# A change to a kernel

A Trainium2 kernel in raw Bass. Each change is traced through the code before it is run; then its result is given, and at the end why.

## The inputs

From the reference program:

~~~python
kernel_name = 'mk_xattn_ffn_d2_seqx_r8_96eee0'
~~~

The reference program's inputs, by name, type and shape:

~~~text
x: float32 [8, 256, 128]
ctx_1024: float32 [8, 256, 128]
itok_BxS_8_8191: int32 [8, 256]
itok_BxS2_1_8191: int32 [8, 256]
mask_BxSxS2_if1: int32 [8, 256, 256]
L0_xattn_wq_w: float32 [128, 128]
L0_xattn_wq_b: float32 [128]
L0_xattn_wk_w: float32 [128, 128]
L0_xattn_wk_b: float32 [128]
L0_xattn_wv_w: float32 [128, 128]
L0_xattn_wv_b: float32 [128]
L0_xattn_wo_w: float32 [128, 128]
L0_xattn_wo_b: float32 [128]
L0_ffn_Wg: float32 [128, 8]
L0_ffn_bg: float32 [8]
L0_ffn_W1: float32 [8, 128, 512]
L0_ffn_b1: float32 [8, 512]
L0_ffn_W2: float32 [8, 512, 128]
L0_ffn_b2: float32 [8, 128]
L1_xattn_W_q: float32 [128, 128]
L1_xattn_W_k: float32 [128, 128]
L1_xattn_W_v: float32 [128, 128]
L1_xattn_W_o: float32 [128, 128]
L1_ffn_W_fc: float32 [512, 128]
L1_ffn_W_proj: float32 [128, 512]
~~~

## The kernel

This version passes the check below. Parts that the changes do not touch are left out, as marked.

~~~python
from contextlib import ExitStack
import numpy as np
import concourse.bass as bass
from concourse import mybir
F32 = mybir.dt.float32
F16 = mybir.dt.float16
BF16 = mybir.dt.bfloat16
I32 = mybir.dt.int32
U32 = mybir.dt.uint32
ALU = mybir.AluOpType
ACT = mybir.ActivationFunctionType
AX = mybir.AxisListType
P = 128
B, S, D, H = 8, 256, 128, 16
DH = D // H
QT = S // P
NT = B * QT
HG = 4
NG = H // HG
NE, HID = 8, 512
# ... lines 21 to 24 left out
W_CHUNK = W_BLOCKS // B
SLOT_TILES = NT + NE - 1
QK = 16.0
SC = QK * QK
MROW = 64.0
WS = 64.0
XT_BUFS, X_BUFS, H_BUFS, HF_BUFS, Y_BUFS = 4, 3, 4, 3, 3
PARTS = 3
KB = 32
KS = KB // 4
NBUF = 3
MASKED = -1e30
def constants():
    eye = np.eye(P, dtype=np.float32)
    before = np.triu(np.ones((P, P), np.float32), 1)
    rows = np.zeros((P, 3), np.float32)
    for r in range(P):
        rows[r, 0] = MROW if r % 4 == 3 and r % KB // 4 < PARTS else 0.0
        rows[r, 1] = MROW if r < KB and PARTS <= r % KS < 2 * PARTS else 0.0
# ... lines 44 to 55 stand in the diff
    names = ["ctx_loaded", "norm_own", "xvar", "xrstd", "xn_ready", "xnT_done", "xnT_copied",
             "q_done", "q_copied", "k_done", "k_copied", "v_done", "v_copied", "q_hi", "q_lo",
             "k_hi", "k_lo", "k_rep", "q_tile", "p1_done", "max_done", "m_parts", "own",
             "mT_done", "mT_copied", "m_rows", "p2_done", "exp_done", "pv_done", "o_copied", "ot_done",
             "ot_norm", "o_rc", "aT_done", "aT_copied", "op_done", "x_added"]
    ly = {n: sem(f"L{index}_{n}") for n in names}
    ly.update(index=index, bias=index == 0, position=index == 1)
    if ly["position"]:
        ly["k_pos"] = sem(f"L{index}_k_pos")
    else:
        ly["x_biased"] = sem(f"L{index}_x_biased")
        ly["vb_turned"], ly["ob_made"] = sem(f"L{index}_vb_turned"), sem(f"L{index}_ob_made")
    return ly
def build(nc, t, out):
    with ExitStack() as ctx:
        def sb(name, shape, dt=F32):
            return ctx.enter_context(nc.sbuf_tensor(name, shape, dt))
        def psum(name, shape, dt=F32):
            return ctx.enter_context(nc.psum_tensor(name, shape, dt))
        def sem(name):
            return ctx.enter_context(nc.semaphore(name))
        X = sb("X", [P, NT + QT, D])
# ... lines 78 to 80 left out
        W = {}
# ... lines 82 to 89 left out
        xn = [sb(f"xn{i}", [P, QT, D]) for i in range(2)]
# ... lines 91 to 103 left out
        q_const = sb("q_const", [KB, NG, S], F16)
# ... lines 105 to 107 left out
        mparts = [sb(f"mparts{i}", [P, 2, QT, HG, KS, 2], F16) for i in range(2)]
        mT = [sb(f"mT{i}", [2 * KB, S], F16) for i in range(2)]
        Pt = [sb(f"Pt{i}", [P, HG, QT * S]) for i in range(NG)]
        Osb = [sb(f"Osb{i}", [P, NG, S]) for i in range(2)]
        rc = sb("rc", [P, QT, H])
        rsum = sb("rsum", [P, QT, H])
        attn = sb("attn", [P, QT, D])
        aT = sb("aT", [P, S])
        S1 = [psum(f"S1_{i}", [P, QT, S]) for i in range(2)]
        S2 = [psum(f"S2_{i}", [P, 2, QT, S]) for i in range(2)]
        M = [psum(f"M{i}", [P, 512]) for i in range(2)]
        M16 = [m[:, :].bitcast(F16) for m in M]
        O_BANK = (1, 0, 1, 1)
        pos_i = sb("pos_i", [P, S], I32)
        pos_f = sb("pos_f", [P, S])
        slope = sb("slope", [P, 1])
        pos_r = sb("pos_r", [P, S])
# ... lines 125 to 141 stand in the diff
        b1c = sb("b1c", [P, HC, NE])
        braw = sb("braw", [P, NE * D // P])
        brest = sb("brest", [P, NE * D // P])
        bparts = sb("bparts", [P, PARTS, NE * D // P], F16)
        b2rows = sb("b2rows", [P, NE * D], F16)
        ones16 = sb("ones16", [P, P], F16)
        wg = sb("wg", [P, NE])
        bg = sb("bg", [P, NE])
# ... lines 150 to 156 stand in the diff
        t1 = sb("t1", [P, NT, NE])
        t2 = sb("t2", [P, NT, NE])
        first = sb("first", [P, NT])
        gate = sb("gate", [P, NT])
# ... lines 161 to 164 left out
        cnt_i = sb("cnt_i", [P, NE], I32)
        cnt_s = sb("cnt_s", [P, NE], I32)
        ntile = sb("ntile", [P, NE])
        tend = sb("tend", [P, NE])
        tstart = sb("tstart", [P, NE])
        slotf = sb("slotf", [P, NT])
        slot = sb("slot", [P, NT], I32)
# ... lines 172 to 179 stand in the diff
        mv_all = sb("mv_all", [P, NT, 2])
        ve_all = sb("ve_all", [P, NT])
        rstd_all = sb("rstd_all", [P, NT])
        xt = [sb(f"xt{i}", [P, D]) for i in range(XT_BUFS)]
        x_t = [sb(f"x_t{i}", [P, P]) for i in range(X_BUFS)]
        w1_t = [sb(f"w1_t{i}", [P, HC, P]) for i in range(X_BUFS)]
        hf = [sb(f"hf{i}", [P, HID]) for i in range(HF_BUFS)]
# ... lines 187 to 195 stand in the diff
        wpr = sb("wpr", [P, HC, D])
        hr, h2 = ([Pt[n][:, 2 * i:2 * i + 2, :].rearrange("p a (k n) -> p (a k) n", k=QT) for i in range(2)]
                  for n in range(2))
        mem = [Pt[2 + i][:, :, :].rearrange("p i (k n) -> p (i k) n", n=S) for i in range(2)]
        spike = [sb(f"spike{i}", [P, STEPS, S], F16) for i in range(2)]
# ... lines 201 to 203 left out
        fin = [sb(f"fin{i}", [P, QT, D]) for i in range(2)]
        ff = {n: sem(f"ff_{n}") for n in ("norm_own", "var", "rstd", "xn", "xT", "xTc", "h", "relu", "sq", "y",
                                          "yc", "mem", "above", "spike", "count", "out", "stored0", "stored1")}
        block = ctx.enter_context(nc.Block())
        def slots_loop(eng, slot_fn):
            for s in range(-3, B + 1):
# ... lines 210 to 212 left out
        def exists(s, d):
            return s is None or 0 <= s + d < B
        def attention_on_tensor(pe, ly, masked, ffn=None):
            def rows_of(h):
                return slice(KB * (h % HG), KB * (h % HG) + KB)
            def p1(b, h, q):
                mm = pe.matmul(S1[h % 2][:, q, :], Qt[b % NBUF][rows_of(h), h // HG, q * P:(q + 1) * P],
                               Kt[b % NBUF][rows_of(h), h // HG, :], start=True, stop=not masked)
                if masked:
                    mm = pe.matmul(S1[h % 2][:, q, :], eye_bf[:, :], mask_bias[:, b * QT + q, :], start=False, stop=True)
                return mm
            def p2(b, pair, hh, k):
                h = 2 * (pair ^ 1) + hh
                mm = pe.matmul(S2[pair % 2][:, hh, k, :], Kt[b % NBUF][rows_of(h), h // HG, k * P:(k + 1) * P],
                               Qt[b % NBUF][rows_of(h), h // HG, :], start=True, stop=not masked)
                for q in range(QT if masked else 0):
                    mm = pe.matmul(S2[pair % 2][:, hh, k, q * P:(q + 1) * P],
# ... lines 230 to 257 left out
            def pv(b, par, g):
# ... lines 259 to 261 left out
                for k in range(QT):
                    for i in range(HG):
                        mm = pe.matmul(M[O_BANK[g]][32 * i:32 * i + 32, 0:S], Vt[par][:, k, HG * g + i, :],
                                       Pt[g][:, i, k * S:(k + 1) * S], start=(k == 0), stop=(k == QT - 1))
                mm.then_inc(ly["pv_done"], 1)
            def m_turn(b, par, half, bank):
                pe.wait_ge(ly["m_parts"], 2 * b + half + 1)
                for q in range(QT):
                    mm = pe.transpose(M16[bank][0:2 * KB, q * P:(q + 1) * P],
                                      mparts[par][:, half, q, :, :, :].rearrange("p i k g -> p (i k g)"), eye16[:, :])
                mm.then_inc(ly["mT_done"], 1)
            def slot_fn(b, par, s):
                new, nxt, cur, old, older = (exists(s, d) for d in (2, 1, 0, -1, -2))
                par1 = 1 - par
                if s == -1 and ly["bias"]:
                    pe.wait_ge(loaded_x, 16 * N_LOADS_X)
                    pe.matmul(M[1][:, 0:D], vb[:, :], W["o", 0][:, :], start=True, stop=True).then_inc(ly["vb_turned"], 1)
# ... lines 279 to 281 left out
                if ffn and s == B:
                    pe.wait_ge(ly["exp_done"], 8 * B - 1)
# ... lines 284 to 290 left out
                if new:
# ... lines 292 to 302 left out
                    for q in range(QT):
                        mm = pe.transpose(M[0][:, q * P:(q + 1) * P], xn[par][:, q, :], eye[:, :])
                    mm.then_inc(ly["xnT_done"], 1)
# ... lines 306 to 328 left out
                if nxt:
# ... lines 330 to 333 left out
                    for k in range(QT):
                        mm = pe.matmul(M[0][:, k * D:(k + 1) * D], ctxT[par1][:, k * P:(k + 1) * P],
                                       W["v", ly["index"]][:, :], start=True, stop=True)
                    mm.then_inc(ly["v_done"], 1)
                if old:
                    pe.wait_ge(ly["o_copied"], 4 * b + 1 if cur else 4 * b)
                    used = eye[:, :].rearrange("p (i r) -> p i r", r=32)[:, :, 0:DH + 1]
                    for q in range(QT):
                        for g in range(NG):
                            n = (q * NG + g) * HG * (DH + 1)
                            mm = pe.matmul(M[1][:, n:n + HG * (DH + 1)], Osb[par1][:, g, q * P:(q + 1) * P], used,
                                           start=True, stop=True)
                    mm.then_inc(ly["ot_done"], 1)
                gate = s == B and ly["bias"]
# ... lines 348 to 362 left out
                if old:
                    pe.wait_ge(ly["ot_norm"], b)
                    for q in range(QT):
                        mm = pe.transpose(M[1][:, q * P:(q + 1) * P], attn[:, q, :], eye[:, :])
                    mm.then_inc(ly["aT_done"], 1)
# ... lines 368 to 370 left out
                if old:
# ... lines 372 to 376 left out
                    for q in range(QT):
                        mm = pe.matmul(M[0][:, q * D:(q + 1) * D], aT[:, q * P:(q + 1) * P], W["o", ly["index"]][:, :],
                                       start=True, stop=True)
                    mm.then_inc(ly["op_done"], 1)
# ... lines 381 to 403 left out
        def attention_on_scalar(act, ly, ffn=None):
            def o_copy(b, par, g):
                act.wait_ge(ly["pv_done"], 4 * b + g + 1)
                act.activation(Osb[par][:, g, :], M[O_BANK[g]][:, 0:S], ACT.Identity,
                               bias=rows[:, 2:3] if ly["position"] else 0.0).then_inc(ly["o_copied"], 1)
            def slot_fn(b, par, s):
                new, nxt, cur, old, older = (exists(s, d) for d in (2, 1, 0, -1, -2))
                def exp(i):
                    if not cur:
                        return
                    if i % 2 == 0 and old:
                        act.wait_ge(ly["pv_done"], 4 * b - 3 + i // 2)
                    act.wait_ge(ly["p2_done"], 8 * b + i + 1)
                    j = 1 - i % 2
                    act.activation(Pt[i // 2][:, 2 * j:2 * j + 2, :].rearrange("p a n -> p (a n)"),
                                   S2[i % 2][:, :, :, :].rearrange("p a k n -> p (a k n)"), ACT.Exp,
                                   scale=1.0 / SC).then_inc(ly["exp_done"], 1)
# ... lines 421 to 438 left out
                if new:
# ... lines 440 to 442 left out
                    act.activation(qf[:, :], M[0][:, 0:S], ACT.Identity, bias=qkbs[:, 0:1] if ly["bias"] else 0.0,
                                   scale=QK / float(np.sqrt(DH))).then_inc(ly["q_copied"], 1)
# ... lines 445 to 464 left out
                gate = s == B and ly["bias"]
# ... lines 466 to 481 left out
        def norm_stats(v, b, own, var, applied=None):
            for q in range(QT):
                i = v.bn_stats(st6[:, q, :], X[:, b * QT + q, :])
            i.then_inc(own, 1)
            v.wait_ge(own, 2 * b + 1)
# ... lines 487 to 491 left out
            i.then_inc(own, 1)
            v.wait_ge(own, 2 * b + 2)
            v.tensor_scalar(ve[:, :], mv[:, :, 1], EPS, None, ALU.add).then_inc(var, 1)
# ... lines 495 to 511 left out
        def attention_on_vector(v, ly, ffn=None):
# ... lines 513 to 525 left out
            def o_norm(b):
# ... lines 527 to 532 left out
                v.tensor_tensor(attn[:, :, :].rearrange("p q (h d) -> p (q h) d", d=DH), ot[:, :, 0:DH],
                                rc[:, :, :].rearrange("p q h -> p (q h)").unsqueeze(2).to_broadcast([P, QT * H, DH]),
                                ALU.mult).then_inc(ly["ot_norm"], 1)
# ... lines 536 to 539 left out
            def slot_fn(b, par, s):
# ... lines 541 to 552 left out
                if s == -2 and ly["position"]:
                    v.wait_ge(moe["gathered1"], 16 * QT)
# ... lines 555 to 557 left out
                if s == -1 and ly["bias"]:
                    v.wait_ge(ly["vb_turned"], 1)
                    v.tensor_tensor(ob[:, :], ob[:, :], M[1][:, 0:D], ALU.add).then_inc(ly["ob_made"], 1)
# ... lines 561 to 563 left out
                if nxt:
# ... lines 565 to 567 left out
                    if old:
                        v.wait_ge(ly["pv_done"], 4 * b)
# ... lines 570 to 573 left out
                if gathering:
                    v.wait_ge(moe["gathered"], 16 * (NT - 2 * QT))
# ... lines 576 to 582 left out
                if s == B and ly["bias"]:
                    v.wait_ge(ly["pv_done"], NG * B - 1)
# ... lines 585 to 592 left out
                if old:
# ... lines 594 to 597 left out
                    v.tensor_tensor(x, M[0][:, 0:S], x, ALU.add).then_inc(ly["x_added"], 1)
            slots_loop(v, slot_fn)
        def key_rests_on_gpsimd(pool, ly, b, nxt):
# ... lines 601 to 603 left out
            pool.tensor_tensor(k_lo[:, :], kf[:, :], k_hi[:, :], ALU.subtract).then_inc(ly["k_lo"], 1)
        def attention_on_gpsimd(pool, ly):
            def parts(b, par, half):
                own = nm[par][:, half, :, :, :].rearrange("p q i g -> p (q i) g")
# ... lines 608 to 613 left out
                pool.tensor_scalar(rest, own, 1.0 / MROW, 0.0, ALU.mult, ALU.add).then_inc(ly["own"], 1)
                pool.wait_ge(ly["own"], base + 1)
                pool.tensor_copy(part[0], rest).then_inc(ly["own"], 1)
                pool.wait_ge(ly["own"], base + 2)
                pool.tensor_tensor(rest, rest, part[0], ALU.subtract).then_inc(ly["own"], 1)
                pool.wait_ge(ly["own"], base + 3)
                pool.tensor_copy(part[1], rest).then_inc(ly["own"], 1)
                pool.wait_ge(ly["own"], base + 4)
                pool.tensor_tensor(part[2], rest, part[1], ALU.subtract).then_inc(ly["m_parts"], 1)
            def slot_fn(b, par, s):
# ... lines 624 to 634 left out
                if new:
# ... lines 636 to 638 left out
                    pool.tensor_tensor(q_lo[par][:, :], qf[:, :], q_hi[par][:, :], ALU.subtract).then_inc(ly["q_lo"], 1)
# ... lines 640 to 644 left out
                        norm_root(pool, b + 3, ly["xvar"], ly["xrstd"])
                        norm_apply_on_gpsimd(pool, ly, b + 3, nxt, 1 - par)
                if nxt and ly["bias"]:
                    pool.wait_ge(ly["ob_made"], 1)
                    pool.tensor_tensor(X[:, (b + 1) * QT:(b + 2) * QT, :], X[:, (b + 1) * QT:(b + 2) * QT, :],
# ... lines 650 to 655 stand in the diff
              .then_inc(moe["weights"], 16)
        def context_on_sync(sp, ly, b, par):
            sp.dma_start(ctxT[par][:, :], t["ctxT"][:, b + 2, :]).then_inc(ly["ctx_loaded"], 16)
        def keys_on_sync(sp, ly, b, nxt):
            sp.wait_ge(ly["k_lo"], b + 3)
# ... lines 661 to 664 left out
            tile = Kt[(b + 2) % NBUF]
# ... lines 666 to 674 left out
        def attention_on_sync(sp, ly, late):
            def rows_of_maximum(b, half):
# ... lines 677 to 679 left out
                sp.dma_start(Qt[b % NBUF][3:P:4, 2 * half:2 * half + 2, :], mT[half][:, :]).then_inc(ly["m_rows"], 16)
            def slot_fn(b, par, s):
# ... lines 682 to 701 left out
                if s in (-1, 0, 1):
                    for dst, src in late[s + 1::3]:
                        sp.dma_start(dst, src).then_inc(loaded_late, 16)
# ... lines 705 to 709 left out
        GATE_AHEAD = B - 2
        def gate_stats(v, start, end):
            v.wait_ge(ly[0]["x_added"], end // QT)
# ... lines 713 to 715 left out
        def gate_variances(v, start, end):
# ... lines 717 to 722 left out
            v.tensor_scalar(ve_all[:, start:end], mv_all[:, start:end, 1], EPS, None, ALU.add).then_inc(moe["var"], 1)
        def gate_norms(v, start, end):
            v.wait_ge(moe["rstd"], 2 if start else 1)
            for b in range(start, end):
# ... lines 727 to 729 left out
                ii.then_inc(moe["xn"], 1)
        def gate_on_vector(v):
# ... lines 732 to 734 left out
            v.wait_ge(loaded_late, 16 * N_LATE)
            v.wait_ge(moe["gm"], B)
            v.tensor_tensor(logit[:, :, :], S1[0][:, 0, 0:NT * NE].rearrange("p (t e) -> p t e", e=NE),
                            bg[:, :].unsqueeze(1).to_broadcast([P, NT, NE]), ALU.add).then_inc(moe["logit"], 1)
# ... lines 739 to 744 left out
        def gate_products(pe, start, end):
            if start == 0:
                pe.wait_ge(loaded_late, 16 * N_LATE)
                pe.wait_ge(ly[0]["max_done"], H * B)
            for b in range(start, end):
                if b < B:
                    pe.wait_ge(moe["xn"], b + 1)
                    if b >= 2:
                        pe.wait_ge(moe["xTc"], b - 1)
                    for q in range(QT):
                        mm = pe.transpose(gate_bank(b)[:, q, :], xn2[:, b * QT + q, :], eye[:, :])
                    mm.then_inc(moe["xT"], 1)
                if b >= 1:
                    c = b - 1
                    pe.wait_ge(moe["xTc"], b)
                    for q in range(QT):
                        i = c * QT + q
                        mm = pe.matmul(S1[0][:, 0, i * NE:(i + 1) * NE], gT[c % 2][:, q * P:(q + 1) * P], wg[:, :],
                                       start=True, stop=True)
                    mm.then_inc(moe["gm"], 1)
        def gate_on_tensor(pe):
            gate_products(pe, GATE_AHEAD, B + 1)
            pe.wait_ge(moe["onehot"], 1)
# ... lines 768 to 773 stand in the diff
                if b >= 2:
                    act.wait_ge(moe["gm"], b - 1)
                act.activation(gT[b % 2][:, :].rearrange("p (q n) -> p q n", q=QT), gate_bank(b), ACT.Copy) \
                   .then_inc(moe["xTc"], 1)
        def gate_on_scalar(act):
            gate_copies(act, GATE_AHEAD, B)
            act.wait_ge(moe["r"], 5)
            act.activation(t2[:, :, :].rearrange("p t e -> p (t e)"), t1[:, :, :].rearrange("p t e -> p (t e)"),
                           ACT.Exp).then_inc(moe["exp"], 1)
        def route_on_vector(v):
            count = [0]
            def step(ins):
                ins.then_inc(moe["r"], 1)
                count[0] += 1
                v.wait_ge(moe["r"], count[0])
            v.wait_ge(moe["logit"], 1)
            te = [P, NT, NE]
            num = route_c[:, 0, :].rearrange("p (t e) -> p t e", e=NE)
            step(v.tensor_reduce(top[:, :], logit[:, :, :], AX.X, ALU.max))
            step(v.tensor_tensor(t1[:, :, :], logit[:, :, :], top[:, :].unsqueeze(2).to_broadcast(te), ALU.is_equal))
            step(v.tensor_tensor(t2[:, :, :], t1[:, :, :], num, ALU.mult))
            step(v.tensor_reduce(first[:, :], t2[:, :, :], AX.X, ALU.min))
            v.tensor_tensor(onehot[:, :, :], num, first[:, :].unsqueeze(2).to_broadcast(te), ALU.is_equal).then_inc(moe["onehot"], 1)
            step(v.tensor_tensor(t1[:, :, :], logit[:, :, :], top[:, :].unsqueeze(2).to_broadcast(te), ALU.subtract))
            v.wait_ge(moe["ranks"], 2)
            step(v.tensor_copy(tot[:, :, :], M[1][:, 0:P].rearrange("p (t e) -> p e t", e=NE)))
            step(v.tensor_tensor_scan(cum[:, :, :].rearrange("p e t -> p (e t)"), route_c[:, 1, :],
                                      tot[:, :, :].rearrange("p e t -> p (e t)"), 0.0, ALU.mult, ALU.add))
            step(v.tensor_scalar(cnt_i[:, :], cum[:, :, NT - 1], float(P - 1), None, ALU.add))
            step(v.tensor_scalar(cnt_s[:, :], cnt_i[:, :], 7, None, ALU.arith_shift_right))
            step(v.tensor_copy(ntile[:, :], cnt_s[:, :]))
            step(v.tensor_tensor_scan(tend[:, :], ones32[:, 0:NE], ntile[:, :], 0.0, ALU.mult, ALU.add))
            step(v.tensor_tensor(tstart[:, :], tend[:, :], ntile[:, :], ALU.subtract))
            step(v.tensor_tensor(rbase[:, :, :], cum[:, :, :], tot[:, :, :], ALU.subtract))
            step(v.scalar_tensor_tensor(rbase[:, :, :], tstart[:, :].unsqueeze(2).to_broadcast([P, NE, NT]), float(P),
                                        rbase[:, :, :], ALU.mult, ALU.add))
            step(v.tensor_tensor(cum[:, :, :], M[0][:, 0:P].rearrange("p (t e) -> p e t", e=NE), rbase[:, :, :], ALU.add))
# ... lines 811 to 816 stand in the diff
            step(v.tensor_reduce(expf[:, :], cmp[:, :, :], AX.X, ALU.add))
            v.tensor_scalar(expert[:, :], expf[:, :], float(NE - 1), None, ALU.min).then_inc(moe["slots"], 1)
# ... lines 819 to 880 stand in the diff
        def is_tile(j):
            return 0 <= j < SLOT_TILES
        def tiles_loop(slot_fn):
            for s in range(-3, SLOT_TILES + 2):
# ... lines 885 to 910 stand in the diff
            pe.wait_ge(moe["slots"], 2)
            pe.wait_ge(moe["weights"], 16 * B)
            pe.wait_ge(moe["brows"], 16 * PARTS)
            first_keys_on_tensor(pe, ly[1])
            def second_weights(e, c):
                w = w_ff[:, NE * HC:, :].rearrange("p (e c) n -> p e (c n)", e=NE)
                return w[:, bass.ds(e, 1), c * P:(c + 1) * P].rearrange("p e n -> p (e n)")
            def experts_of(j, n):
                _, values = nc.values_load_multi_w_load_instructions(
                    expert[0:1, j:j + n], engines=[mybir.EngineType.PE], min_val=0, max_val=NE - 1,
                    skip_runtime_bounds_check_because="a tile's expert is a count of experts, clamped to the last")
                return values
            def first(j):
                pe.wait_ge(moe["w1"], j + 1)
                pe.wait_ge(moe["xc"], j + 1)
                if j >= H_BUFS:
                    pe.wait_ge(moe["hf"], j - H_BUFS + 1)
                for c in range(HC):
                    mm = pe.matmul(S2[j % H_BUFS // 2][:, j % 2, c // 2, (c % 2) * P:(c % 2 + 1) * P],
                                   w1_t[j % X_BUFS][:, c, :], x_t[j % X_BUFS][:, :], start=True, stop=True)
                mm.then_inc(moe["h"], 1)
            def turn(j):
                pe.wait_ge(moe["xt"][j % XT_BUFS], 16 * (j // XT_BUFS + 1))
                if j == 0:
                    pe.wait_ge(ly[1]["k_copied"], 1)
                if j >= 2:
                    pe.wait_ge(moe["xc"], j - 1)
                pe.transpose(M[j % 2][:, 0:P], xt[j % XT_BUFS][:, :], eye[:, :]).then_inc(moe["tT"], 1)
            def second(j, e):
                pe.wait_ge(moe["hf"], j + 1)
                if j >= 2:
                    pe.wait_ge(moe["ysb"], j - 1)
# ... lines 943 to 945 left out
                pe.matmul(o, ones16[:, :], b2rows[:, bass.ds(e * D, D)], start=False, stop=True).then_inc(moe["y"], 1)
# ... lines 947 to 958 left out
        def experts_on_scalar(act):
            keys_on_scalar(act, ly[1], -2, False)
            act.wait_ge(moe["slots"], 2)
            for j in range(SLOT_TILES):
# ... lines 963 to 966 left out
                for c in range(HC):
                    i = act.activation(hf[j % HF_BUFS][:, c * P:(c + 1) * P],
                                       S2[j % H_BUFS // 2][:, j % 2, c // 2, (c % 2) * P:(c % 2 + 1) * P],
                                       ACT.Silu, bias=b1c[:, c, bass.ds(e, 1)])
                i.then_inc(moe["hf"], 1)
        def experts_on_vector(v):
            def w1_of(e):
                w = w_ff[:, 0:NE * HC, :].rearrange("p (e c) n -> p e (c n)", e=NE)
                return w[:, bass.ds(e, 1), :].rearrange("p e n -> p (e n)")
            v.wait_ge(moe["slots"], 2)
            v.wait_ge(moe["weights"], 16 * B)
            def slot_fn(s):
                if is_tile(s + 3):
# ... lines 980 to 983 left out
                    v.tensor_copy(w1_t[j % X_BUFS][:, :, :].rearrange("p c n -> p (c n)"),
                                  w1_of(e)).then_inc(moe["w1"], 1)
                    v.wait_ge(moe["tT"], j + 1)
                    v.tensor_copy(x_t[j % X_BUFS][:, :], M[j % 2][:, 0:P]).then_inc(moe["xc"], 1)
                if is_tile(s - 1):
                    j = s - 1
                    v.wait_ge(moe["y"], j + 1)
# ... lines 991 to 997 stand in the diff
        def add_experts(v, start, end):
            for i in range(start, end):
                ii = v.scalar_tensor_tensor(X[:, i, :], yg[:, i, :], gate[:, i:i + 1], X[:, i, :], ALU.mult, ALU.add)
            ii.then_inc(moe["x"], 1)
# ... lines 1002 to 1012 left out
        def ffn_on_vector(v):
            def apply(b, par):
                if reused(b):
                    v.wait_ge(ff["xT"], b - 1)
                norm_apply(v, b, xn[par], ff["rstd"], ff["xn"])
# ... lines 1018 to 1034 left out
            def result(b, par):
                v.wait_ge(ff["count"], b + 1)
                if reused(b):
                    v.wait_ge(ff[f"stored{par}"], 8 * (b - par))
                v.scalar_tensor_tensor(fin[par][:, :, :].rearrange("p q d -> p (q d)"), S1[1][:, 0, :], 1.0 / STEPS,
                                       X[:, bass.ds(QT * b, QT), :].rearrange("p q d -> p (q d)"),
                                       ALU.mult, ALU.add).then_inc(ff["out"], 1)
# ... lines 1042 to 1054 left out
        def ffn_on_tensor(pe):
            def slot_fn(b, par, s):
                if s == -1:
                    pe.wait_ge(ly[1]["x_added"], B)
                if exists(s, 2):
# ... lines 1060 to 1062 left out
                    for c in range(HC):
                        mm = pe.matmul(S2[par][:, c // 2, c % 2, :], wfc[:, c * P:(c + 1) * P], gT[par][:, :],
                                       start=True, stop=True)
                    mm.then_inc(ff["h"], 1)
                if exists(s, 3):
                    pe.wait_ge(ff["xn"], b + 4)
                    if s != -3:
                        pe.wait_ge(ff["xTc"], b + 3)
                    for q in range(QT):
                        mm = pe.transpose(S1[0][:, q, 0:P], xn[1 - par][:, q, :], eye[:, :])
                    mm.then_inc(ff["xT"], 1)
                if exists(s, 1):
# ... lines 1075 to 1077 left out
                    for q in range(QT):
                        for c in range(HC):
                            mm = pe.matmul(M[1 - par][:, q * D:(q + 1) * D], h2[1 - par][:, c, q * P:(q + 1) * P], wpr[:, c, :],
                                           start=(c == 0), stop=(c == HC - 1))
                    mm.then_inc(ff["y"], 1)
                if exists(s, -1):
# ... lines 1084 to 1086 left out
                    for k in range(STEPS):
                        mm = pe.matmul(S1[1][:, 0, :], eye16[:, :], spike[1 - par][:, k, :], start=(k == 0),
                                       stop=(k == STEPS - 1))
                    mm.then_inc(ff["count"], 1)
            return slot_fn
        def ffn_on_scalar(act):
            def slot_fn(b, par, s):
# ... lines 1094 to 1119 left out
                if exists(s, -1):
                    act.wait_ge(ff["above"], b)
                    if reused(b - 1):
                        act.wait_ge(ff["count"], b - 2)
                    act.activation(spike[1 - par][:, :, :], above[:, :, :], ACT.Sign).then_inc(ff["spike"], 1)
            return slot_fn
        def ffn_on_sync(sp):
            for b in range(B):
# ... lines 1128 to 1130 left out
            for par in range(2):
                sp.wait_ge(ff[f"stored{par}"], 16 * (B // 2))
        @block.sync
        def _(sp):
            first = QT * 2
            context_on_sync(sp, ly[0], -2, 0)
            for dst, src in [(W["k", 0][:, :], t["wk0"]), (X[:, 0:first, :], t["x"][:, 0:first, :]), (W["q", 0][:, :], t["wq0"])]:
                sp.dma_start(dst, src).then_inc(loaded, 16)
            for dst, src in [(X[:, first:NT, :], t["x"][:, first:NT, :]), (W["v", 0][:, :], t["wv0"]),
                             (W["o", 0][:, :], t["wo0"])]:
                sp.dma_start(dst, src).then_inc(loaded_x, 16)
            late = [(W[n, 1][:, :], t[f"w{n}1"]) for n in "qkvo"]
            late += [(slope[:, :], t["c_slope"]), (before[:, :], t["c_before"]), (route_c[:, :, :], t["c_route"]),
                     (wg[:, :], t["wg"]), (bg[:, :], t["bg"].partition_broadcast(P)), (braw[:, :], t["braw"]), (b1c[:, :, :], t["b1c"]),
                     (wfc[:, :], t["wfc"]), (wpr[:, :, :], t["wpr"])]
            late += [(pos_i[b * H:(b + 1) * H, :], t["pos"][b:b + 1, :].partition_broadcast(H)) for b in range(B)]
# ... lines 1147 to 1161 stand in the diff
        @block.gpsimd
        def _(pool):
            pool.wait_ge(loaded, 16 * N_LOADS)
# ... lines 1165 to 1171 stand in the diff
        @block.scalar
        def _(act):
            for dst, src in [(qkb[:, :], t["qkb"]), (eye[:, :], t["c_eye"]), (rows[:, :], t["c_rows"])]:
                act.dma_start(dst, src).then_inc(loaded, 16)
# ... lines 1176 to 1178 left out
            act.wait_ge(inited, N_INIT)
# ... lines 1180 to 1184 left out
            attention_on_scalar(act, ly[1], ffn)
            ffn_loop(act, ffn)
        @block.vector
        def _(v):
# ... lines 1189 to 1195 stand in the diff
                v.memset(Kt[i][:, :, :], 0.0).then_inc(zeroed, 1)
            v.memset(q_const[:, :, :], 0.0).then_inc(zeroed, 1)
            for i in range(2):
                v.memset(mparts[i][:, :, :, :, :, :], 0.0).then_inc(zeroed, 1)
                v.memset(Vt[i][:, :, :, :], 0.0).then_inc(zeroed, 1)
            v.memset(pos_parts[:, :, :], 0.0).then_inc(zeroed, 1)
            v.wait_ge(zeroed, N_ZEROED)
            for i in range(2):
                v.memset(mparts[i][:, :, :, :, PARTS:2 * PARTS, :].rearrange("p a q i k g -> p (a q i) (k g)"), MROW).then_inc(inited, 1)
                v.memset(Vt[i][:, :, :, DH], 1.0).then_inc(inited, 1)
            v.memset(pos_parts[:, 0:PARTS, :], MROW).then_inc(inited, 1)
            v.wait_ge(loaded, 16 * N_LOADS)
# ... lines 1208 to 1214 stand in the diff
            v.tensor_scalar(qkbs[:, 0:1], qkb[:, 0:1], QK / float(np.sqrt(DH)), None, ALU.mult).then_inc(inited, 1)
            v.tensor_scalar(qkbs[:, 1:2], qkb[:, 1:2], QK, None, ALU.mult).then_inc(inited, 1)
            v.wait_ge(inited, N_INIT)
# ... lines 1218 to 1225 stand in the diff
            ffn_loop(v, ffn)
        @block.tensor
        def _(pe):
            pe.wait_ge(loaded, 16 * N_LOADS)
            pe.wait_ge(inited, N_INIT)
# ... lines 1231 to 1238 stand in the diff
            with pe.If(any_masked == 1):
                attention_on_tensor(pe, ly[1], True, ffn)
            with pe.Else():
                attention_on_tensor(pe, ly[1], False, ffn)
            ffn_loop(pe, ffn)
def head_order():
    return [(HG * g + i) * DH + d for i in range(HG) for d in range(DH) for g in range(NG)]
def kernel(**inputs):
    import concourse.bacc as bacc
    from concourse.bass_utils import run_bass_kernel_spmd
    a = {k: np.asarray(v) for k, v in inputs.items()}
    lay = np.ascontiguousarray
    qo = ko = head_order()
    arrays = {
        "x": lay(a["x"].reshape(NT, P, D).transpose(1, 0, 2)),
        "ctxT": lay(a["ctx_1024"].transpose(2, 0, 1)),
        "pos": lay(a["itok_BxS2_1_8191"]),
        "qkb": lay(np.stack([a["L0_xattn_wq_b"][qo], a["L0_xattn_wk_b"][ko], a["L0_xattn_wv_b"]], axis=1)),
        "ob": a["L0_xattn_wo_b"],
        "mask": lay(a["mask_BxSxS2_if1"].reshape(NT, P, S).transpose(1, 0, 2).reshape(P, NT * S)),
# ... lines 1259 to 1279 left out
~~~

## The check

Each version is built for the chip and then run in the instruction-level simulator with its race detector on. The run must end, and the outputs must be finite and agree with the reference within bounds. A version can fail by a data race, a semaphore race, a deadlock, NaN or inf, wrong values, a read of memory that it has not written, or a refusal by the build. The simulator fills memory that was never written with NaN and refuses most reads of bytes that still belong to an earlier tile. The race detector takes semaphore waits and drains, with what follows from them, as order. Queue order serves between TensorE's matmuls and transposes, except in the row-tile case below; on another engine it does not order a compute instruction's write after an earlier compute instruction's read, whatever the distance. It also counts as data races, when nothing orders them, two engines on one PSUM bank and 32-partition quadrant, reads included; two matmuls from different row tiles of one tiling mode into one bank and quadrant; and two Pool instructions in which different Q7 cores both read or both write the same 16 partitions, the cores being counted from each operand's start partition. A wait on an engine's compute instruction covers its earlier compute instructions. Most reads of SBUF or PSUM bytes last written under another tensor's name are refused, padding included.

## Change 1, to the kernel above

~~~diff
--- before.py
+++ after.py
@@ -44,12 +44,13 @@
         rows[r, 2] = 1.0 if r % KB == DH else 0.0
     slopes = (2.0 ** (-8.0 / H)) ** np.arange(1, H + 1, dtype=np.float64)
     slope_col = np.tile(slopes.astype(np.float32), B)[:, None]
-    route = np.zeros((P, 3, P), np.float32)
+    route = np.zeros((P, 4, P), np.float32)
     route[:, 0] = np.tile(np.arange(NE) - NE, NT)
     run = np.ones((NE, NT), np.float32)
     run[:, 0] = 0.0
     route[:, 1] = run.reshape(-1)
     route[:, 2] = np.arange(P)
+    route[:, 3, 0:NT] = np.arange(NT) * P + np.arange(P)[:, None]
     return {"c_eye": eye, "c_before": before, "c_rows": rows, "c_slope": slope_col,
             "c_route": route}
 def layer(index, sem):
@@ -125,17 +126,18 @@
         pos_parts = sb("pos_parts", [P, KS, S], F16)
         mask_bias = sb("mask_bias", [P, NT, S], BF16)
         eye_bf = sb("eye_bf", [P, P], BF16)
-        mask_min = sb("mask_min", [P, 1])
+        mask_min = sb("mask_min", [P, NT])
+        mask_least = sb("mask_least", [P, 1])
         mask_hit = sb("mask_hit", [P, 1])
         mask_any = sb("mask_any", [P, 1], I32)
-        mk = {n: sem(f"mask_{n}") for n in ("raw", "own", "count", "any")}
+        mk = {n: sem(f"mask_{n}") for n in ("raw", "bias", "own", "count", "any")}
         layers = ly = [layer(0, sem), layer(1, sem)]
         loaded, loaded_x, loaded_late, pos_stored = sem("loaded"), sem("loaded_x"), sem("loaded_late"), sem("pos_stored")
         inited, zeroed = sem("inited"), sem("zeroed")
         N_LOADS, N_LOADS_X, N_LATE = 6, 4, 21
         N_PARTS_MADE = 8
         N_ZEROED = NBUF + 1 + 2 + 2 + 1
-        N_INIT = 6 + NBUF + 1 + 2 + 2 + 1 + 5
+        N_INIT = 5 + NBUF + 1 + 2 + 2 + 1 + 5
         pos_dram = nc.dram_tensor("pos_parts_dram", (B, H, KS, S), F16).ap()
         parts_made = sem("parts_made")
         w_ff = sb("w_ff", [P, W_BLOCKS, P])
@@ -150,7 +152,7 @@
         xn2 = Pt[2][:, :, :].rearrange("p i (t d) -> p (i t) d", d=D)
         before = sb("before", [P, P])
         ones32 = sb("ones32", [P, P])
-        route_c = sb("route_c", [P, 3, P])
+        route_c = sb("route_c", [P, 4, P])
         logit = sb("logit", [P, NT, NE])
         top = sb("top", [P, NT])
         onehot = sb("onehot", [P, NT, NE])
@@ -172,8 +174,14 @@
         cmp = sb("cmp", [P, SLOT_TILES, NE])
         expf = sb("expf", [P, SLOT_TILES])
         expert = sb("expert", [P, SLOT_TILES], I32)
-        zero = sb("zero", [P, D])
-        xs_dram = nc.dram_tensor("sorted_x", (SLOT_TILES * P, D), F32).ap()
+        within = sb("within", [P, NT])
+        tile_of = sb("tile_of", [P, NT])
+        tile_i = sb("tile_i", [P, NT], I32)
+        is_tile_of = sb("is_tile_of", [P, NT, SLOT_TILES])
+        token_at = sb("token_at", [P, NT, SLOT_TILES], F16)
+        is_row = sb("is_row", [P, NT, P], F16)
+        source = sb("source", [P, SLOT_TILES], I32)
+        xn_dram = nc.dram_tensor("normed_x", (NT * P, D), F32).ap()
         ys_dram = nc.dram_tensor("sorted_y", (SLOT_TILES * P, D), F32).ap()
         gT = [sb(f"gT{i}", [P, S]) for i in range(2)]
         st_all = sb("st_all", [P, NT, 6])
@@ -187,9 +195,9 @@
         ysb = [sb(f"ysb{i}", [P, D]) for i in range(Y_BUFS)]
         yg = Pt[3][:, :, :].rearrange("p i (t d) -> p (i t) d", d=D)
         moe = {n: sem(f"moe_{n}") for n in (
-            "weights", "bsplit", "brows", "zfill",
+            "weights", "bsplit", "brows", "xn_stored", "rows_known", "tokens_known", "sourced", "source",
             "norm_own", "var", "rstd", "xn", "xT", "xTc", "gm", "logit",
-            "r", "exp", "gate", "onehot", "ranks", "slots", "scattered", "tT", "xc", "w1", "h", "hf", "y", "ysb", "gathered0", "gathered1", "gathered", "x")}
+            "r", "exp", "gate", "onehot", "ranks", "slots", "tT", "xc", "w1", "h", "hf", "y", "ysb", "gathered0", "gathered1", "gathered", "x")}
         moe["xt"] = [sem(f"moe_xt{i}") for i in range(XT_BUFS)]
         moe["stored"] = [sem(f"moe_stored{i}") for i in range(Y_BUFS)]
         wfc = sb("wfc", [P, HID])
@@ -650,6 +658,10 @@
                                        ob[:, :].unsqueeze(1).to_broadcast([P, QT, D]), ALU.add).then_inc(ly["x_biased"], 1)
                 if nxt and ly["position"]:
                     parts(b + 1, 1 - par, 0)
+                if s == 3 and ly["bias"]:
+                    biases_on_gpsimd(pool)
+                if s == 4 and ly["bias"]:
+                    positions_on_gpsimd(pool)
             slots_loop(pool, slot_fn)
         def load_weights(sp, n):
             sp.dma_start(w_ff[:, W_CHUNK * n:W_CHUNK * n + W_CHUNK, :], t["w"][:, W_CHUNK * n:W_CHUNK * n + W_CHUNK, :]) \
@@ -768,6 +780,12 @@
             oh = onehot[:, :, :].rearrange("p t e -> p (t e)")
             pe.matmul(M[0][:, 0:P], before[:, :], oh, start=True, stop=True).then_inc(moe["ranks"], 1)
             pe.matmul(M[1][:, 0:P], ones32[:, :], oh, start=True, stop=True).then_inc(moe["ranks"], 1)
+            pe.wait_ge(moe["tokens_known"], 1)
+            for i in range(NT):
+                if i % 4 == 0:
+                    pe.wait_ge(moe["rows_known"], i // 4 + 1)
+                mm = pe.matmul(S1[1][:, 0, 0:SLOT_TILES], is_row[:, i, :], token_at[:, i, :], start=(i == 0), stop=(i == NT - 1))
+            mm.then_inc(moe["sourced"], 1)
         def gate_copies(act, start, end):
             for b in range(start, end):
                 act.wait_ge(moe["xT"], b + 1)
@@ -811,6 +829,21 @@
             step(v.tensor_tensor(cum[:, :, :], cum[:, :, :], onehot[:, :, :].rearrange("p t e -> p e t"), ALU.mult))
             step(v.tensor_reduce(slotf[:, :], cum[:, :, :].rearrange("p e t -> p t e"), AX.X, ALU.add))
             v.tensor_copy(slot[:, :], slotf[:, :]).then_inc(moe["slots"], 1)
+            v.wait_ge(moe["slots"], 1)
+            step(v.tensor_scalar(tile_i[:, :], slot[:, :], 7, None, ALU.arith_shift_right))
+            step(v.tensor_copy(tile_of[:, :], tile_i[:, :]))
+            step(v.scalar_tensor_tensor(within[:, :], tile_of[:, :], -float(P), slotf[:, :], ALU.mult, ALU.add))
+            ij = [P, NT, SLOT_TILES]
+            step(v.tensor_tensor(is_tile_of[:, :, :], tile_of[:, :].unsqueeze(2).to_broadcast(ij),
+                                 route_c[:, 2, 0:SLOT_TILES].unsqueeze(1).to_broadcast(ij), ALU.is_equal))
+            v.tensor_tensor(token_at[:, :, :], is_tile_of[:, :, :], route_c[:, 3, 0:NT].unsqueeze(2).to_broadcast(ij),
+                            ALU.mult).then_inc(moe["tokens_known"], 1)
+            for i in range(NT):
+                made = v.tensor_scalar(is_row[:, i, :], route_c[:, 2, :], within[:, i:i + 1], None, ALU.is_equal)
+                if i % 4 == 3:
+                    made.then_inc(moe["rows_known"], 1)
+            v.wait_ge(moe["sourced"], 1)
+            v.tensor_copy(source[:, :], S1[1][:, 0, 0:SLOT_TILES]).then_inc(moe["source"], 1)
             je = [P, SLOT_TILES, NE]
             step(v.tensor_tensor(cmp[:, :, :], tend[:, :].unsqueeze(1).to_broadcast(je),
                                  route_c[:, 2, 0:SLOT_TILES].unsqueeze(2).to_broadcast(je), ALU.is_le))
@@ -819,62 +852,75 @@
             v.wait_ge(moe["exp"], 1)
             step(v.tensor_reduce(gsum[:, :], t2[:, :, :], AX.X, ALU.add))
             v.reciprocal(gate[:, :], gsum[:, :]).then_inc(moe["gate"], 1)
-        def biases_on_vector(v):
-            v.memset(b2rows[:, :], 0.0).then_inc(moe["bsplit"], 1)
-            v.tensor_scalar(brest[:, :], braw[:, :], WS, None, ALU.mult).then_inc(moe["bsplit"], 1)
-            v.wait_ge(moe["bsplit"], 2)
-            v.tensor_copy(bparts[:, 0, :], brest[:, :]).then_inc(parts_made, 1)
-            v.wait_ge(parts_made, 1)
-            v.tensor_tensor(brest[:, :], brest[:, :], bparts[:, 0, :], ALU.subtract).then_inc(parts_made, 1)
-            v.wait_ge(parts_made, 2)
-            v.tensor_copy(bparts[:, 1, :], brest[:, :]).then_inc(moe["bsplit"], 1)
-            v.wait_ge(moe["bsplit"], 3)
-            v.tensor_tensor(bparts[:, 2, :], brest[:, :], bparts[:, 1, :], ALU.subtract).then_inc(moe["bsplit"], 1)
-            v.tensor_copy(pos_f[:, :], pos_i[:, :]).then_inc(parts_made, 1)
-            v.wait_ge(parts_made, 3)
-            v.tensor_scalar(pos_r[:, :], pos_f[:, :], slope[:, 0:1], SC / MROW, ALU.mult, ALU.mult).then_inc(parts_made, 1)
-            v.wait_ge(parts_made, 4)
-            v.tensor_copy(pos_parts[:, PARTS, :], pos_r[:, :]).then_inc(parts_made, 1)
-            v.wait_ge(parts_made, 5)
-            v.tensor_tensor(pos_r[:, :], pos_r[:, :], pos_parts[:, PARTS, :], ALU.subtract).then_inc(parts_made, 1)
-            v.wait_ge(parts_made, 6)
-            v.tensor_copy(pos_parts[:, PARTS + 1, :], pos_r[:, :]).then_inc(parts_made, 1)
-            v.wait_ge(parts_made, 7)
-            v.tensor_tensor(pos_parts[:, PARTS + 2, :], pos_r[:, :], pos_parts[:, PARTS + 1, :], ALU.subtract).then_inc(parts_made, 1)
+        def biases_on_gpsimd(pool):
+            pool.wait_ge(loaded_late, 16 * N_LATE)
+            pool.memset(b2rows[:, :], 0.0).then_inc(moe["bsplit"], 1)
+            pool.tensor_scalar(brest[:, :], braw[:, :], WS, 0.0, ALU.mult, ALU.add).then_inc(moe["bsplit"], 1)
+            pool.wait_ge(moe["bsplit"], 2)
+            pool.tensor_copy(bparts[:, 0, :], brest[:, :]).then_inc(parts_made, 1)
+            pool.wait_ge(parts_made, 1)
+            pool.tensor_tensor(brest[:, :], brest[:, :], bparts[:, 0, :], ALU.subtract).then_inc(parts_made, 1)
+            pool.wait_ge(parts_made, 2)
+            pool.tensor_copy(bparts[:, 1, :], brest[:, :]).then_inc(moe["bsplit"], 1)
+            pool.wait_ge(moe["bsplit"], 3)
+            pool.tensor_tensor(bparts[:, 2, :], brest[:, :], bparts[:, 1, :], ALU.subtract).then_inc(moe["bsplit"], 1)
+        def positions_on_gpsimd(pool):
+            pool.tensor_copy(pos_f[:, :], pos_i[:, :]).then_inc(parts_made, 1)
+            pool.wait_ge(parts_made, 3)
+            pool.tensor_scalar(pos_r[:, :], pos_f[:, :], slope[:, 0:1], SC / MROW, ALU.mult, ALU.mult).then_inc(parts_made, 1)
+            pool.wait_ge(parts_made, 4)
+            pool.tensor_copy(pos_parts[:, PARTS, :], pos_r[:, :]).then_inc(parts_made, 1)
+            pool.wait_ge(parts_made, 5)
+            pool.tensor_tensor(pos_r[:, :], pos_r[:, :], pos_parts[:, PARTS, :], ALU.subtract).then_inc(parts_made, 1)
+            pool.wait_ge(parts_made, 6)
+            pool.tensor_copy(pos_parts[:, PARTS + 1, :], pos_r[:, :]).then_inc(parts_made, 1)
+            pool.wait_ge(parts_made, 7)
+            pool.tensor_tensor(pos_parts[:, PARTS + 2, :], pos_r[:, :], pos_parts[:, PARTS + 1, :], ALU.subtract).then_inc(parts_made, 1)
         def mask_raw(n):
             return Pt[n][:, :, :].rearrange("p i n -> p (i n)").bitcast(I32)
-        def mask_on_sync(sp):
-            sp.wait_ge(ly[0]["pv_done"], NG * B)
-            for n in range(2):
-                sp.dma_start(mask_raw(n), t["mask"][:, n * 2048:(n + 1) * 2048]).then_inc(mk["raw"], 16)
-        def mask_on_vector(v):
-            v.wait_ge(mk["raw"], 32)
-            for n in range(2):
-                v.tensor_scalar(mask_bias[:, n * NT // 2:(n + 1) * NT // 2, :].rearrange("p t n -> p (t n)"),
-                                mask_raw(n), 0.0, MASKED, ALU.is_equal, ALU.mult).then_inc(mk["own"], 1)
-            v.wait_ge(mk["own"], 2)
-            v.tensor_reduce(mask_min[:, :], mask_bias[:, :, :].rearrange("p t n -> p (t n)"), AX.X, ALU.min).then_inc(mk["own"], 1)
-            v.wait_ge(mk["own"], 3)
-            v.tensor_scalar(mask_hit[:, :], mask_min[:, :], 0.0, None, ALU.is_lt).then_inc(mk["own"], 1)
+        MASK_LOADS = 8
+        def mask_on_sync(sp, n):
+            w = NT * S // MASK_LOADS
+            sp.dma_start(mask_raw(n // 4)[:, n % 4 * w:n % 4 * w + w], t["mask"][:, n * w:n * w + w]).then_inc(mk["raw"], 16)
+        def mask_on_vector(v, i):
+            if i % 2 == 0:
+                v.wait_ge(mk["raw"], 16 * (i // 2 + 1))
+            v.tensor_scalar(mask_bias[:, i, :], mask_raw(i // 8)[:, i % 8 * S:i % 8 * S + S], 0.0, MASKED,
+                            ALU.is_equal, ALU.mult).then_inc(mk["bias"], 1)
+            if i:
+                v.tensor_reduce(mask_min[:, i - 1:i], mask_bias[:, i - 1, :], AX.X, ALU.min).then_inc(mk["own"], 1)
+        def mask_count_on_vector(v):
+            v.wait_ge(mk["bias"], NT)
+            v.tensor_reduce(mask_min[:, NT - 1:NT], mask_bias[:, NT - 1, :], AX.X, ALU.min).then_inc(mk["own"], 1)
+            v.wait_ge(mk["own"], NT)
+            v.tensor_reduce(mask_least[:, :], mask_min[:, :], AX.X, ALU.min).then_inc(mk["own"], 1)
+            v.wait_ge(mk["own"], NT + 1)
+            v.tensor_scalar(mask_hit[:, :], mask_least[:, :], 0.0, None, ALU.is_lt).then_inc(mk["own"], 1)
             v.wait_ge(mk["count"], 1)
             v.tensor_scalar(mask_any[:, :], S2[0][:, 0, 0, 0:1], 1.0, None, ALU.min).then_inc(mk["any"], 1)
         def mask_on_tensor(pe):
-            pe.wait_ge(mk["own"], 4)
+            pe.wait_ge(mk["own"], NT + 2)
+            pe.wait_ge(moe["hf"], SLOT_TILES)
             pe.matmul(S2[0][:, 0, 0, 0:1], ones32[:, :], mask_hit[:, :], start=True, stop=True).then_inc(mk["count"], 1)
-        def scatter_on_gpsimd(pool):
-            pool.wait_ge(moe["slots"], 1)
-            pool.wait_ge(moe["xn"], B)
-            pool.wait_ge(moe["zfill"], 16)
-            for i in range(NT):
-                pool.indirect_dma_start(xs_dram, bass.IndirectOffsetOnAxis(ap=slot[:, i:i + 1].bitcast(U32), axis=0),
-                                        xn2[:, i, :], None).then_inc(moe["scattered"], 16)
+        def inputs_on_gpsimd(pool, start, end):
+            for j in range(start, end):
+                if j >= XT_BUFS:
+                    pool.wait_ge(moe["tT"], j - XT_BUFS + 1)
+                pool.indirect_dma_start(xt[j % XT_BUFS][:, :], None, xn_dram,
+                                        bass.IndirectOffsetOnAxis(ap=source[:, j:j + 1].bitcast(U32), axis=0)) \
+                    .then_inc(moe["xt"][j % XT_BUFS], 16)
         def gather(pool, start, end):
             for i in range(start, end):
                 pool.indirect_dma_start(yg[:, i, :], None, ys_dram,
                                         bass.IndirectOffsetOnAxis(ap=slot[:, i:i + 1].bitcast(U32), axis=0)) \
                     .then_inc(moe[f"gathered{i // QT}" if i < 2 * QT else "gathered"], 16)
         def gather_on_gpsimd(pool):
+            pool.wait_ge(moe["source"], 1)
+            pool.wait_ge(moe["xn_stored"], 16 * 2)
+            inputs_on_gpsimd(pool, 0, XT_BUFS)
             key_rests_on_gpsimd(pool, ly[1], -2, False)
+            inputs_on_gpsimd(pool, XT_BUFS, SLOT_TILES)
+            pool.wait_ge(moe["slots"], 1)
             for i in range(Y_BUFS):
                 pool.wait_ge(moe["stored"][i], 16 * len(range(i, SLOT_TILES, Y_BUFS)))
             gather(pool, 0, 2 * QT)
@@ -885,26 +931,21 @@
                 slot_fn(s)
         def reused(b):
             return not isinstance(b, int) or b >= 2
+        def normed_on_sync(sp, start, end):
+            sp.wait_ge(moe["xn"], end)
+            rows_out = xn_dram.rearrange("(i p) d -> p i d", p=P)
+            sp.dma_start(rows_out[:, start * QT:end * QT, :], xn2[:, start * QT:end * QT, :]).then_inc(moe["xn_stored"], 16)
         def experts_on_sync(sp):
             context_on_sync(sp, ly[1], -2, 0)
-            sp.wait_ge(moe["scattered"], 16 * NT)
-            sp.wait_ge(moe["slots"], 2)
-            def load(j):
-                if j >= XT_BUFS:
-                    sp.wait_ge(moe["tT"], j - XT_BUFS + 1)
-                sp.dma_start(xt[j % XT_BUFS][:, :], xs_dram.rearrange("(j p) d -> j p d", p=P)[j, :, :]) \
-                  .then_inc(moe["xt"][j % XT_BUFS], 16)
             def store(j):
                 sp.wait_ge(moe["ysb"], j + 1)
                 sp.dma_start(ys_dram.rearrange("(j p) d -> j p d", p=P)[j, :, :], ysb[j % Y_BUFS][:, :]) \
                   .then_inc(moe["stored"][j % Y_BUFS], 16)
             def slot_fn(s):
-                if s + 2 >= 0 and is_tile(s + 2 + XT_BUFS):
-                    load(s + 2 + XT_BUFS)
                 if is_tile(s - 1):
                     store(s - 1)
-            for j in range(XT_BUFS):
-                load(j)
+                if 0 <= s < MASK_LOADS:
+                    mask_on_sync(sp, s)
             keys_on_sync(sp, ly[1], -2, False)
             tiles_loop(slot_fn)
         def experts_on_tensor(pe):
@@ -991,7 +1032,10 @@
                     if j >= Y_BUFS:
                         v.wait_ge(moe["stored"][j % Y_BUFS], 16 * (j // Y_BUFS))
                     v.tensor_copy(ysb[j % Y_BUFS][:, :], S1[j % 2][:, 0, 0:D]).then_inc(moe["ysb"], 1)
+                if 0 <= s - 3 < NT:
+                    mask_on_vector(v, s - 3)
             tiles_loop(slot_fn)
+            mask_count_on_vector(v)
             v.wait_ge(moe["gate"], 1)
             v.wait_ge(moe["gathered0"], 16 * QT)
             add_experts(v, 0, QT)
@@ -1147,15 +1191,13 @@
             assert len(late) == N_LATE
             keys_on_sync(sp, ly[0], -2, False)
             attention_on_sync(sp, ly[0], late)
-            sp.wait_ge(inited, N_INIT)
-            sp.dma_start(xs_dram.rearrange("(j p) d -> p j d", p=P), zero[:, :].unsqueeze(1).to_broadcast([P, SLOT_TILES, D])) \
-              .then_inc(moe["zfill"], 16)
-            mask_on_sync(sp)
+            normed_on_sync(sp, 0, GATE_AHEAD)
             sp.wait_ge(moe["bsplit"], 4)
             for c in range(PARTS):
                 sp.dma_start(b2rows[c:c + 1, :], bparts[:, c, :]).then_inc(moe["brows"], 16)
             sp.wait_ge(parts_made, N_PARTS_MADE)
             sp.dma_start(pos_dram.rearrange("b h k n -> (b h) k n"), pos_parts[:, :, :]).then_inc(pos_stored, 16)
+            normed_on_sync(sp, GATE_AHEAD, B)
             experts_on_sync(sp)
             attention_on_sync(sp, ly[1], [])
             ffn_on_sync(sp)
@@ -1165,7 +1207,6 @@
             pool.wait_ge(inited, N_INIT)
             attention_on_gpsimd(pool, ly[0])
             gate_on_gpsimd(pool)
-            scatter_on_gpsimd(pool)
             gather_on_gpsimd(pool)
             attention_on_gpsimd(pool, ly[1])
             ffn_on_gpsimd(pool)
@@ -1189,7 +1230,6 @@
             v.memset(X[:, NT:NT + QT, :], 0.0).then_inc(inited, 1)
             v.memset(mhalf[:, :], -0.5).then_inc(inited, 1)
             v.memset(minus_one[:, :], -1.0).then_inc(inited, 1)
-            v.memset(zero[:, :], 0.0).then_inc(inited, 1)
             v.memset(ones32[:, :], 1.0).then_inc(inited, 1)
             v.memset(ones16[:, :], 1.0 / WS).then_inc(inited, 1)
             for i in range(NBUF):
@@ -1208,7 +1248,7 @@
             for i in range(NBUF):
                 v.tensor_scalar(Kt[i][:, :, :], Kt[i][:, :, :], rows[:, 0:1], None, ALU.add).then_inc(inited, 1)
             v.tensor_scalar(q_const[:, :, :], q_const[:, :, :], rows[0:KB, 1:2], None, ALU.add).then_inc(inited, 1)
-            v.wait_ge(inited, 6)
+            v.wait_ge(inited, 5)
             v.tensor_scalar(vb[:, :], ones32[:, :], qkb[:, 2:3], None, ALU.mult).then_inc(inited, 1)
             v.tensor_copy(eye16[:, :], eye[:, :]).then_inc(inited, 1)
             v.tensor_copy(eye_bf[:, :], eye[:, :]).then_inc(inited, 1)
@@ -1218,8 +1258,6 @@
             attention_on_vector(v, ly[0])
             gate_on_vector(v)
             route_on_vector(v)
-            biases_on_vector(v)
-            mask_on_vector(v)
             experts_on_vector(v)
             ffn = ffn_on_vector(v)
             attention_on_vector(v, ly[1], ffn)
@@ -1231,8 +1269,8 @@
             first_keys_on_tensor(pe, ly[0])
             attention_on_tensor(pe, ly[0], False)
             gate_on_tensor(pe)
+            experts_on_tensor(pe)
             mask_on_tensor(pe)
-            experts_on_tensor(pe)
             pe.wait_ge(mk["any"], 1)
             any_masked = pe.value_load(mask_any[0:1, 0:1], min_val=0, max_val=1)
             ffn = ffn_on_tensor(pe)
~~~

### Trace

1. Hunks in order.
- `route` and `route_c` grow to 4 rows. Row 3 holds token numbers.
- `mask_min` becomes [P, NT]. `mask_least` and semaphore `mask_bias` are new. `N_INIT` drops by one.
- `zero` and `xs_dram` go. `within`, `tile_of`, `tile_i`, `is_tile_of`, `token_at`, `is_row`, `source` and `xn_dram` come, with semaphores xn_stored, rows_known, tokens_known, sourced and source.
- Pool takes the bias and position splits in layer 0, at s == 3 and s == 4.
- PE adds 16 matmuls into `S1[1][:, 0, 0:SLOT_TILES]`. Vector builds their operands and copies `source`.
- The mask is loaded by 8 DMAs on `mk["raw"]` and converted in 16 pieces, both inside the tile loops.
- Pool gathers the xt tiles. Sync stores normed rows and no longer loads tiles.
- `mask_on_tensor` moves behind the experts.

2. Initialisation. The first printed `inited` memsets are X, mhalf, minus_one, ones32 and ones16, which is 5, matching `v.wait_ge(inited, 5)`. Losing `zero` removes one from `N_INIT`. The counts agree.

3. Bias split on Pool. `bsplit` goes 1, 2, then 3 after the second part, then 4 after the third. `parts_made` goes 1, 2. Then positions give 3, 4, 5, 6, 7, 8, equal to `N_PARTS_MADE`. Inputs: `braw`, `slope` and `pos_i` are late loads, covered by `pool.wait_ge(loaded_late, 16 * N_LATE)`, with 4 + 9 + 8 = 21 transfers. Those are issued by sync at s = -1, 0, 1, before Pool's s = 3. All operands are in SBUF. Each read of a previous result has a wait. `pos_parts` was preset by Vector before `inited` reached `N_INIT`, which Pool waited for. Sync waits for bsplit 4 and parts_made 8. Sound.

4. Token numbers. Are they exact in F16? The greatest is 15 * 128 + 127 = 2047, and F16 holds integers up to 2048 exactly. `out[r, j]` sums `is_row[p,i,r] * token_at[p,i,j]`, a single nonzero term per occupied slot, and 0 for an empty slot, so the gather reads valid row 0. The row in `xn_dram` is i * 128 + p, the same numbering as `"(i p) d -> p i d"`.

5. Ordering of the new routing. `tile_i`, `tile_of`, `within` and `is_tile_of` each pass through `step`, which waits. `token_at` increments tokens_known, and PE waits for it. Groups of four `is_row` writes increment rows_known at i = 3, 7, 11, 15, and PE waits for 1..4 at i = 0, 4, 8, 12; a wait on an engine's compute instruction covers its earlier compute instructions. `start` at i = 0 clears the bank's bits, and no other group is open there. Logits are in S1[0], another bank. Vector reads S1[1] after `sourced`; PE's expert writes to S1[1] follow `pe.wait_ge(moe["slots"], 2)`, which comes after that read and a chain of stepped Vector waits.

6. Deadlock question. PE finishes ranks, then needs tokens_known, which Vector reaches after ranks. Vector needs `sourced`, which needs only rows_known. Pool needs source and xn_stored 32. Sync stores the second piece after `wait_ge(moe["xn"], B)` and the Pool splits, both finished in layer 0's time. Pool's first four inputs need no tT. `key_rests_on_gpsimd` needs layer 1 keys, for which PE needs slots 2 and brows 48. Sync's `keys_on_sync` needs k_lo, which Pool gives before its input loop. No cycle in the printed lines.

7. xt buffers. Input j = 4 waits tT >= 1, so turn(0) has read xt[0]. The semaphore is one per buffer and PE waits 16 * (j // 4 + 1). The next transfer on that semaphore is issued after the PE has consumed the former one. Each wait has one set of increments.

8. Mask destination. Pt[0] and Pt[1] lost the `pv_done` wait. Is layer 0 finished with them? Sync has waited for xn B; gate norms follow `x_added` B, which follows the last output projection on PE, after the last pv. That closes it. Widths: w = 4096 / 8 = 512, and four pieces fill 2048 words.

9. Mask semaphore. Sync: `if 0 <= s < MASK_LOADS: mask_on_sync(sp, s)`, each `.then_inc(mk["raw"], 16)`. Vector: `v.wait_ge(mk["raw"], 16 * (i // 2 + 1))` for even i at slot i + 3. What keeps transfer 1 from being issued before Vector has seen transfer 0? Sync at slot n first runs `store(n - 1)`, waiting ysb >= n. Vector raises ysb to n in its own slot n. Vector's first raw wait (16) is at the end of its slot 3, after ysb is 3. So sync may have issued transfers 0, 1, 2 and 3 by then, and nothing on sync waits for `mk["raw"]`.

10. Middle trip: i = 2 at slot 5 waits 32, with transfers up to 5 issuable. Last: i = 14 waits 128, the total, so that wait is unambiguous. The wait for 16 can be met by increments from different transfers. The Trainium skill's DMA page says that completion is not FIFO per issuing engine, and that with two DMAs in flight on one semaphore a wait for 16·(k+1) can pass before DMA k has fully landed. No other wait ahead of Vector's first raw wait implies transfer 0's completion: Vector first waits for `moe["stored"]` in slot 4, and `ysb` comes from Vector. The ambiguity stands, and the piece in Pt[0] read at i = 0 is then also unordered with its transfer.

11. Mask conversion. `tensor_reduce(... mask_bias[:, i - 1, :] ...)` reads what Vector wrote a slot earlier, without waiting for `mk["bias"]`. Between them stand the w1 copy, the x_t copy, ysb and bias i. The skill's Vector page reports the stale read only between consecutive ops, gone with one intervening op. The final piece is covered by `v.wait_ge(mk["bias"], NT)`. This is weaker than step 10. own totals 16, 17, 18, and PE waits NT + 2 = 18.

12. `mask_on_tensor` writes S2[0] after hf 23, so Scalar has read all banks. Vector reads it after count. Fine.

13. Space grows by about 7 KiB a partition (is_row 4096, is_tile_of 1472, token_at 736 bytes and smaller); the total cannot be formed.

14. Weighing: routing, gathering and the moved splits hold. The one established fault is `mk["raw"]`: eight transfers share a semaphore with intermediate waits and several in flight. It should be met at Vector's first mask wait, for 16, as a semaphore race, with a data race on Pt[0] as the companion reading.

Verdict before the run: it fails with a semaphore race (chance of passing: 13 in 100).

### Result

The version failed with a semaphore race.

~~~text
SemaphoreRace: DVE (I-3698) waits for semaphore $100 mask_raw >= 16, which can be met by SP (I-267) (incremented it to 16) and also by SP (I-273) (incremented it to 48): on hardware the wait may pass after either.
~~~

## Trying a fix

Steps 9 and 10 found it: the DVE wait `mask_raw >= 16` on $100 is met by SP's I-267 (to 16) or I-273 (to 48), since `mask_on_sync` never waits for an earlier transfer. Each issue must follow the previous completion. Step 11's unordered `mask_bias` read also gets a wait.

~~~diff
--- before.py
+++ after.py
@@ -882,8 +882,12 @@
         def mask_on_sync(sp, n):
             w = NT * S // MASK_LOADS
+            if n:
+                sp.wait_ge(mk["raw"], 16 * n)
             sp.dma_start(mask_raw(n // 4)[:, n % 4 * w:n % 4 * w + w], t["mask"][:, n * w:n * w + w]).then_inc(mk["raw"], 16)
         def mask_on_vector(v, i):
             if i % 2 == 0:
                 v.wait_ge(mk["raw"], 16 * (i // 2 + 1))
+            if i:
+                v.wait_ge(mk["bias"], i)
             v.tensor_scalar(mask_bias[:, i, :], mask_raw(i // 8)[:, i % 8 * S:i % 8 * S + S], 0.0, MASKED,
                             ALU.is_equal, ALU.mult).then_inc(mk["bias"], 1)
~~~

Transfer n is issued only after `mk["raw"]` reaches 16 * n, so increments beyond a Vector wait come after those it counted. No semaphore or memory is added. Each transfer completes without Vector's help, so SP cannot deadlock there. The `mk["bias"]` wait counts exactly the i earlier writes. The remaining risk is a second fault that the first one hid, in the routing, the gathers or left-out lines. Chance of passing: 82 in 100.

The patched version passed the check.

The run confirms that serialising the transfers clears the race; the patched version was not run on a chip. The patch cures the fault and gives up the overlap between mask transfers. "Each issue must follow the previous completion" is too strong: a semaphore per transfer, waited on in `mask_on_vector`, would also do. No run tested the `mk["bias"]` wait alone, so neither its need nor "unordered" is proven.

## Why change 1 failed

A wait for a partial count of equal DMA increments that no other wait has covered is safe only if every increment it does not count is ordered after the wait or after the increments it counted; the message rests on this. Before the change, two transfers shared `mk["raw"]`, but Vector waited once, for 32, their full total. The Trainium skill's DMA page describes stale data seen on trn2 from such sharing. A chip could thus read stale mask words (not run).

The trace in hindsight. Step 9 decided it, by finding transfers 0 to 3 issuable before the first wait, and step 10 drew the conclusion. Both hold for the first wait, for 16.

The second doubt, step 11, was left open as "weaker than step 10". The failing run does not settle it, since it stopped at the other wait. The patched version waits for `mk["bias"]` to reach i before the reduce, and no run shows whether the checker would have refused the read without it.

Step 2 counts only the printed memsets, and step 6 limits itself to printed lines. The patched version's pass agrees with both.

To carry over. When a bulk load on one semaphore is split into pieces consumed by partial counts, check that every increment which a wait does not count is ordered after that wait or after the increments that it counts. Keeping one piece in flight achieves this, and a semaphore for each piece in flight avoids the partial counts; neither is the only way.
